# A change to a kernel

A Trainium2 kernel in Tile. Each change is traced through the code before it is run; then its result is given, and at the end why.

## The inputs

The reference program's inputs, by name, type and shape:

~~~text
L0_attn_x: float32 [16, 256, 256]
L0_attn_nu_log: float32 [32]
L0_attn_theta_log: float32 [32]
L0_attn_B_re: float32 [32, 256]
L0_attn_B_im: float32 [32, 256]
L0_attn_C_re: float32 [256, 32]
L0_attn_C_im: float32 [256, 32]
L0_attn_D: float32 [256]
L0_ffn_proj1: float32 [1024, 256]
L0_ffn_proj1_bias: float32 [1024]
L0_ffn_proj2: float32 [256, 1024]
L0_ffn_proj2_bias: float32 [256]
L0_ffn_gate_w: float32 [256, 8]
L1_attn_Wq: float32 [256, 3072]
L1_attn_Wkv_a: float32 [256, 128]
L1_attn_kv_norm_w: float32 [64]
L1_attn_Wkv_b: float32 [64, 4096]
L1_attn_Wo: float32 [2048, 256]
L1_ffn_base_w: float32 [256, 256]
L1_ffn_base_b: float32 [256]
L1_ffn_router_w: float32 [8, 256]
L1_ffn_router_b: float32 [8]
L1_ffn_lora_A: float32 [8, 256, 16]
L1_ffn_lora_B: float32 [8, 16, 256]
~~~

## The kernel

This version passes the check below. Parts that the changes do not touch are left out, as marked.

~~~python
import math
from contextlib import ExitStack
import numpy as np
import concourse.bass as bass
import concourse.tile as tile
from concourse import mybir
from concourse.masks import make_causal_mask, make_identity
from concourse._compat import with_exitstack
F32 = mybir.dt.float32
I32 = mybir.dt.int32
AF = mybir.ActivationFunctionType
ALU = mybir.AluOpType
AX = mybir.AxisListType
PSUM = bass.MemoryType.PSUM
P = 128
B, S, D = 16, 256, 256
NTOK = B * S
CH = 512
NCH = NTOK // CH
TPC = CH // P
NST = 32
FF = 1024
NFC = FF // P
NH = 16
NPAIR = NH // 2
NOPE, ROPE, VD, KVL = 128, 64, 128, 64
HR = ROPE // 2
NE, LR = 8, 16
LN_EPS = 1e-5
RMS_EPS = 1.1920928955078125e-07
LORA_SCALE = 32.0 / 16.0
BIG = 1e30
NWARM = 8
MAGIC = 12582912.0
@with_exitstack
def tile_two_layers(ctx: ExitStack, tc: tile.TileContext, d: dict, out: bass.AP):
    nc = tc.nc
    class InOrder:
        def __init__(self, engine):
            self.engine, self.last = engine, None
        def __getattr__(self, name):
            def call(*args, **kw):
                r = getattr(self.engine, name)(*args, **kw)
                if self.last is not None:
                    tc.add_manual_dep(
                        r.ins, self.last.name,
                        mybir.DependencyInfo(
                            mybir.DependencyClass.NoSync, mybir.DependencyReason.DATA
                        ),
                        reason="order",
                    )
                self.last = r.ins
                return r
            return call
    class Later:
        def __init__(self):
            self.todo, self.done, self.marks = [], 0, {}
        def mark(self, name):
            self.marks[name] = self.done + len(self.todo)
        def on(self, engine):
            later = self
            class Engine:
                def __getattr__(self, name):
                    return lambda *args, **kw: later.todo.append(
                        lambda: getattr(engine, name)(*args, **kw)
                    )
            return Engine()
        def write(self, n=None):
            if isinstance(n, str):
                n = self.marks[n] - self.done
            n = len(self.todo) if n is None else n
            for f in self.todo[:n]:
                f()
            del self.todo[:n]
            self.done += n
    pe = InOrder(nc.tensor)
    const = ctx.enter_context(tc.tile_pool(name="const", bufs=1))
    xpool = ctx.enter_context(tc.tile_pool(name="xres", bufs=1))
    w1 = ctx.enter_context(tc.tile_pool(name="w1", bufs=1))
    x_dram = d["x"].rearrange("b s d -> (b s) d")
    out_dram = out.rearrange("b s d -> (b s) d")
    X = []
    for ch in range(NCH):
        xt = xpool.tile([P, TPC, D], F32, tag=f"x{ch}", name=f"x{ch}")
        X.append(xt)
    def load_x(ch, e=nc.sync):
        e.dma_start(
            X[ch], x_dram[ch * CH : (ch + 1) * CH, :].rearrange("(j p) e -> p j e", p=P)
        )
    ident = const.tile([P, P], F32, tag="ident", name="ident")
    make_identity(nc, ident)
    mhalf = const.tile([P, TPC], F32, tag="mhalf", name="mhalf")
    nc.gpsimd.memset(mhalf, -0.5)
    phalf = const.tile([P, 1], F32, tag="phalf", name="phalf")
    nc.gpsimd.memset(phalf, 0.5)
    halfpi = const.tile([P, 1], F32, tag="halfpi", name="halfpi")
    nc.gpsimd.memset(halfpi, math.pi / 2)
    rot_q = const.tile([P, 2, S], F32, tag="rot_q", name="rot_q")
    kmask = const.tile([P, 32], F32, tag="kmask", name="kmask")
    rope_k = const.tile([P, 3, TPC, HR], F32, tag="rope_k", name="rope_k")
    desc = const.tile([P, TPC, NE], F32, tag="desc", name="desc")
    wlat = w1.tile([P, 2, NH, KVL], F32, tag="wlat", name="wlat")
    wrope = w1.tile([P, 2, NH // 4, 2, 4, HR], F32, tag="wrope", name="wrope")
    wkva = w1.tile([P, 2, P], F32, tag="wkva", name="wkva")
    wout = w1.tile([P, NPAIR, D], F32, tag="wout", name="wout")
    wmid = w1.tile([P, 2, P + NE], F32, tag="wmid", name="wmid")
    wbase = w1.tile([P, 2, D], F32, tag="wbase", name="wbase")
    wlb = w1.tile([P, D], F32, tag="wlb", name="wlb")
    bb_bc = w1.tile([P, D], F32, tag="bb_bc", name="bb_bc")
    rb_bc = w1.tile([P, NE], F32, tag="rb_bc", name="rb_bc")
    kvw_bc = w1.tile([P, KVL], F32, tag="kvw_bc", name="kvw_bc")
    def spread_rope(wraw, g):
        for c in range(2):
            for r in range(2):
                g.tensor_copy(
                    wrope[:, c, :, r, :, :],
                    wraw[c][:, :, HR * r : HR * r + HR].rearrange("p (g h) f -> p g h f", h=4),
                )
# ... lines 119 to 134 left out
    def layer_norm(pool, src, dst, tag, v=nc.vector, g=nc.gpsimd, between=None):
        st = pool.tile([P, TPC, 6], F32, tag="ln_st", name=f"st_{tag}")
        mv = pool.tile([P, TPC, 2], F32, tag="ln_mv", name=f"mv_{tag}")
        ve = pool.tile([P, TPC], F32, tag="ln_ve", name=f"ve_{tag}")
        rs = pool.tile([P, TPC], F32, tag="ln_rs", name=f"rs_{tag}")
# ... lines 140 to 152 left out
    def transpose_rows(psum, ptag, src, dst, tag, a=nc.scalar, v=nc.vector):
        for c in range(2):
            ps = psum.tile([P, CH], F32, tag=ptag, name=f"tp_{tag}_{c}")
            for j in range(TPC):
                pe.transpose(
                    ps[:, j * P : (j + 1) * P], src[:, j, c * P : (c + 1) * P], ident
                )
            if c == 0:
                a.copy(dst[:, c, :], ps)
            else:
                v.tensor_copy(dst[:, c, :], ps)
    def bc(ap, n):
        return ap.unsqueeze(1).to_broadcast([ap.shape[0], n, ap.shape[1]])
    def bc_in(ap, n):
        return ap.unsqueeze(2).to_broadcast([ap.shape[0], ap.shape[1], n])
    sm1 = ctx.enter_context(tc.tile_pool(name="sm1", bufs=2))
    x1 = ctx.enter_context(tc.tile_pool(name="x1", bufs=2))
    ak = ctx.enter_context(tc.tile_pool(name="ak1", bufs=2))
    qm = ctx.enter_context(tc.tile_pool(name="qm1", bufs=2))
    qr = ctx.enter_context(tc.tile_pool(name="qr1", bufs=1))
    qp = ctx.enter_context(tc.tile_pool(name="q1", bufs=2))
# ... lines 174 to 178 left out
    def m1(name, shape):
        return place["pool"].tile(shape, F32, tag=place["tag"], name=name)
# ... lines 181 to 185 left out
    def norm_begin(ch, ve=ve, gp=gp):
        k = chunks[ch]
        st = sm1.tile([P, TPC, 6], F32, tag="ln_st", name=f"st_1_{ch}")
        k.mv = sm1.tile([P, TPC, 2], F32, tag="ln_mv", name=f"mv_1_{ch}")
        v = sm1.tile([P, TPC], F32, tag="ln_ve", name=f"ve_1_{ch}")
        k.rs = sm1.tile([P, TPC], F32, tag="ln_rs", name=f"rs_1_{ch}")
        for j in range(TPC):
            ve.bn_stats(st[:, j, :], X[ch][:, j, :])
        for j in range(TPC):
            ve.bn_aggr(k.mv[:, j, :], st[:, j, :])
        ve.tensor_scalar(v, k.mv[:, :, 1], LN_EPS, None, ALU.add)
        gp.tensor_tensor(k.rs, v, mhalf, ALU.pow)
    def norm_end(ch):
        k = chunks[ch]
        k.xn = x1.tile([P, TPC, D], F32, tag="xn", name=f"xn1_{ch}", bufs=1)
        for j in range(TPC):
            ve.tensor_scalar(
                k.xn[:, j, :], X[ch][:, j, :], k.mv[:, j, 0:1], k.rs[:, j : j + 1],
                ALU.subtract, ALU.mult,
            )
    def transpose_chunk(ch):
        k = chunks[ch]
        k.xnT = x1.tile([P, 2, CH], F32, tag="xnT", name=f"xnT1_{ch}")
        for c in range(2):
            ps = m1(f"tp_1_{ch}_{c}", [P, CH])
            for j in range(TPC):
                pe.transpose(ps[:, j * P : (j + 1) * P], k.xn[:, j, c * P : (c + 1) * P], ident)
            ac.copy(k.xnT[:, c, :], ps)
    def kv_begin(ch):
# ... lines 215 to 222 left out
        k.row = ak.tile([P, TPC, P], F32, tag="row", name=f"row_{ch}")
        k.tmp = tmp = ak.tile([P, 3, TPC, KVL], F32, tag="tmp", name=f"tmp_{ch}", bufs=1)
        sq, ra, rb = tmp[:, 0], tmp[:, 1], tmp[:, 2]
        ss = sm1.tile([P, TPC], F32, tag="ss", name=f"ss_{ch}")
        k.rk = sm1.tile([P, TPC], F32, tag="rk", name=f"rk_{ch}")
# ... lines 228 to 238 left out
    def kv_end(ch):
        k = chunks[ch]
        sq = k.tmp[:, 0]
        ve.tensor_tensor(sq, k.pkv[:, :, 0:KVL], bc_in(k.rk, KVL), ALU.mult)
        ve.tensor_tensor(k.row[:, :, 0:KVL], sq, bc(kvw_bc, TPC), ALU.mult)
    def key_chunk(ch):
        k = chunks[ch]
        pk = m1(f"pk_{ch}", [P, CH])
        for j in range(TPC):
            pe.transpose(pk[:, j * P : (j + 1) * P], k.row[:, j, :], ident)
        k.kT = ak.tile([P, CH], F32, tag="kT", name=f"kT_{ch}")
        ac.copy(k.kT, pk)
    def router_chunk(ch):
        k = chunks[ch]
        lg = sm1.tile([P, TPC, NE], F32, tag="lg", name=f"lg_{ch}")
        mid = ak.tile([P, TPC, P], F32, tag="tmp", name=f"mid_{ch}", bufs=1)
# ... lines 255 to 267 left out
        def t3(name):
            return sm1.tile([P, TPC, NE], F32, tag=name, name=f"{name}_{ch}")
        def t2(name):
            return sm1.tile([P, TPC], F32, tag=name, name=f"{name}_{ch}")
        def first_max(l, n, between=None):
            m, fm, eq, oh = t2(f"m{n}"), t2(f"fm{n}"), t3(f"eq{n}"), t3(f"oh{n}")
            ve.tensor_reduce(m, l, AX.X, ALU.max)
            if between:
                between(m)
            ve.tensor_tensor(eq, l, bc_in(m, NE), ALU.is_equal)
            ve.tensor_tensor(eq, eq, desc, ALU.mult)
            ve.tensor_reduce(fm, eq, AX.X, ALU.max)
            ve.tensor_tensor(oh, desc, bc_in(fm, NE), ALU.is_equal)
            return m, oh
        ex = t3("ex")
        def exps(m):
            ve.tensor_tensor(ex, lg, bc_in(m, NE), ALU.subtract)
            ac.activation(ex, ex, AF.Exp)
# ... lines 286 to 300 left out
    G = 4
    NG = NH // G
    NQ = S // 32
    SCALE = 1.0 / math.sqrt(NOPE + ROPE)
# ... lines 305 to 307 left out
    def query_mm(n, t):
        q = groups[n]
        ch, g = divmod(n, NG)
        k = chunks[ch]
        if t == 0:
            q.qg = qp.tile([P, CH // 32, G, 32], F32, tag="qg", name=f"qg_{n}")
            q.rot = qr.tile([P, 2, CH], F32, tag="qrot", name=f"qrot_{n}")
            q.mul, q.ps = [None, None], [None] * 4
        q.ps[t] = ps = m1(f"pq_{n}_{t}", [P, CH])
        for c in range(2):
            if t < 2:
                w = wrope[:, c, g, t, :, :].rearrange("p h f -> p (h f)")
            else:
                h0 = g * G + 2 * (t - 2)
                w = wlat[:, c, h0 : h0 + 2, :]
            pe.matmul(ps, w, k.xnT[:, c, :], start=(c == 0), stop=(c == 1))
    def query_mul(n, t):
        q = groups[n]
        q.mul[t] = m = qm.tile([P, 2, CH], F32, tag="qmul", name=f"qmul_{n}_{t}")
        for r in range(2):
            ve.tensor_tensor(
                m[:, r, :].rearrange("p (b s) -> p b s", b=2),
                q.ps[t].rearrange("p (b s) -> p b s", b=2),
                bc(rot_q[:, r, :], 2), ALU.mult,
            )
    def query_lat(n, t):
        q = groups[n]
        for hh in range(2):
            ac.mul(
                q.qg[0:64, :, 2 * (t - 2) + hh, :],
                q.ps[t][64 * hh : 64 * hh + 64, :].rearrange("p (a q) -> p a q", q=32), SCALE,
            )
    def query_rot(n):
        q = groups[n]
        m0, m1_ = q.mul
        gp.tensor_tensor(q.rot[:, 0, :], m0[:, 0, :], m1_[:, 1, :], ALU.subtract)
        gp.tensor_tensor(q.rot[:, 1, :], m1_[:, 0, :], m0[:, 1, :], ALU.add)
    def query_move(n):
        q = groups[n]
        for r in range(2):
            for h in range(G):
                sp.dma_start(
                    q.qg[64 + 32 * r : 96 + 32 * r, :, h, :],
                    q.rot[32 * h : 32 * h + 32, r, :].rearrange("p (a q) -> p a q", q=32),
                )
    with ExitStack() as l0:
        w0 = l0.enter_context(tc.tile_pool(name="w0", bufs=1))
        sm = l0.enter_context(tc.tile_pool(name="sm0", bufs=3))
        a2 = l0.enter_context(tc.tile_pool(name="a0", bufs=2))
        hpool = l0.enter_context(tc.tile_pool(name="h0", bufs=10))
        banks_r = l0.enter_context(tc.tile_pool(name="ps0r", bufs=1, space=PSUM))
        banks_f = l0.enter_context(tc.tile_pool(name="ps0f", bufs=1, space=PSUM))
        def bank_of(shape, tag, name):
            pool = banks_f if tag[0] == "f" else banks_r
            return pool.tile(shape, F32, tag=tag, name=name)
        class Ring:
            def __init__(self, *names):
                self.names, self.n = names, 0
            def tile(self, shape, dtype, tag, name):
                self.n += 1
                return bank_of(shape, self.names[(self.n - 1) % len(self.names)], name)
        FIRST = 3
# ... lines 370 to 372 left out
        wraw = [qm.tile([P, NH, ROPE], F32, tag="qmul", name=f"wraw{c}") for c in range(2)]
        p1T = w0.tile([P, 2, FF], F32, tag="p1T", name="p1T")
        p2T = w0.tile([P, NFC, D], F32, tag="p2T", name="p2T")
        b1 = w0.tile([P, NFC], F32, tag="b1", name="b1")
        b2_bc = w0.tile([P, D], F32, tag="b2_bc", name="b2_bc")
        d_bc = w0.tile([P, D], F32, tag="d_bc", name="d_bc")
        bst = w0.tile([P, D], F32, tag="bst", name="bst")
        cst = w0.tile([P, D], F32, tag="cst", name="cst")
        sgn = w0.tile([P, 3], F32, tag="sgn", name="sgn")
        par = w0.tile([P, 2], F32, tag="par", name="par")
# ... lines 383 to 386 left out
        def load_p1(e, f0, f1):
            e.dma_start(p1T[:, :, f0:f1], p1d[:, :, f0:f1])
# ... lines 389 to 403 left out
        for ch in range(2, NCH):
            load_x(ch)
        load_layer1(wraw)
        def norm0(ch, between=None):
            xn = a2.tile([P, TPC, D], F32, tag="xn", name=f"xn0_{ch}")
            layer_norm(sm, X[ch], xn, f"0_{ch}", v0, g0, between)
            return xn
        def turn0(ch, xn):
            xnT = a2.tile([P, 2, CH], F32, tag="xnT", name=f"xnT0_{ch}")
            if ch == 1:
                transpose_rows(ps_mm, "mm", xn, xnT, f"0_{ch}", a0, v0)
            else:
                transpose_rows(ps_mm, "mm", xn, xnT, f"0_{ch}")
            return xnT
# ... lines 418 to 421 left out
        def exp_of(x, n, tag):
            t = [w0.tile([P, n], F32, tag=f"e{tag}{i}", name=f"e{tag}{i}") for i in range(5)]
            ki = w0.tile([P, n], I32, tag=f"e{tag}k", name=f"e{tag}k")
# ... lines 425 to 442 left out
        def tiny(name, n=1):
            return w0.tile([P, n], F32, tag=name, name=name)
# ... lines 445 to 477 left out
        bT = w0.tile([P, 2, 2 * NST], F32, tag="bT", name="bT")
        bsc = w0.tile([P, D], F32, tag="bsc", name="bsc")
        pv.tensor_scalar(bsc[0 : 2 * NST, :], bst[0 : 2 * NST, :], gs[0 : 2 * NST], None, ALU.mult)
        later.mark("gain")
        rot = w0.tile([P, 8, 2], F32, tag="rot", name="rot")
        u = tiny("u")
        f = tiny("f")
        def unit(k):
            c, s = rot[:, k, 0:1], rot[:, k, 1:2]
            pv.tensor_tensor(u, c, c, ALU.mult)
            pv.scalar_tensor_tensor(f, s, s, u, ALU.mult, ALU.add)
            pv.tensor_scalar(f, f, -0.5, 1.5, ALU.mult, ALU.add)
            pv.tensor_scalar(rot[:, k, :], rot[:, k, :], f, None, ALU.mult)
# ... lines 491 to 500 left out
        ct = w0.tile([P, S], F32, tag="ct", name="ct")
        stb = w0.tile([P, S], F32, tag="stb", name="stb")
        dtmp = w0.tile([P, 2, S // 2], F32, tag="dtmp", name="dtmp")
# ... lines 504 to 516 left out
        sns = w0.tile([P, S], F32, tag="sns", name="sns")
        pv.tensor_scalar(sns, stb, sgn[:, 1:2], -1.0, ALU.mult, ALU.mult)
        decay = w0.tile([P, S], F32, tag="decay", name="decay")
# ... lines 520 to 522 left out
        def turn_b():
            psb = ps_mm.tile([P, 2, 2 * NST], F32, tag="mm", name="psb")
            for c in range(2):
                pe.transpose(
                    psb[:, c, :], bsc[0 : 2 * NST, c * P : (c + 1) * P], ident[0 : 2 * NST, 0 : 2 * NST]
                )
            a0.copy(bT, psb)
        csc = w0.tile([P, D], F32, tag="csc", name="csc")
        pv.tensor_scalar(csc, cst, sgn[:, 1:2], None, ALU.mult)
        HG = 4
        folds = {}
        def fold_load(g):
            hs = slice(g * HG, (g + 1) * HG)
            big = qp.tile([P, 2, HG, D], F32, tag="qg", name=f"wqn_wo{g}")
            small = qm.tile([P, 2, HG, KVL], F32, tag="qmul", name=f"wkb_wvb{g}")
            wqn, wo, wkb, wvb = big[:, 0], big[:, 1], small[:, 0], small[:, 1]
            nc.sync.dma_start(wqn, d["wq_nopeT"][hs].rearrange("h p e -> p h e"))
            nc.sync.dma_start(wkb, d["wkb_T"][:, hs, :])
            nc.sync.dma_start(wvb, d["wvb_T"][:, hs, :])
            nc.sync.dma_start(
                wo, d["Wo"][g * HG * P : (g + 1) * HG * P, :].rearrange("(h p) e -> p h e", p=P)
            )
            folds[g] = wqn, wo, wkb, wvb
        def fold_keys(g, ring, v):
            wqn, wo, wkb, wvb = folds[g]
            hs = slice(g * HG, (g + 1) * HG)
            psq = ring.tile([P, 2, HG // 2, 2, KVL], F32, tag="mm", name=f"psq{g}")
            for h in range(HG):
                for c in range(2):
                    pe.matmul(
                        psq[:, c, h // 2, h % 2, :], wqn[:, h, c * P : (c + 1) * P],
                        wkb[:, h, :], start=True, stop=True,
                    )
            v.tensor_copy(wlat[:, :, hs, :], psq.rearrange("p c a b f -> p c (a b) f"))
        def fold_values(g, ring, a):
            wqn, wo, wkb, wvb = folds[g]
            prs = slice(g * HG // 2, (g + 1) * HG // 2)
            pso = ring.tile([P, HG // 2, D], F32, tag="mm", name=f"pso{g}")
            for h in range(HG):
                pe.matmul(
                    pso[64 * (h % 2) : 64 * (h % 2) + 64, h // 2, :], wvb[:, h, :],
                    wo[:, h, :], start=True, stop=True,
                )
            a.copy(wout[:, prs, :], pso)
        def fold_heads(g):
            fold_load(g)
            fold_keys(g, ps_mm, nc.vector)
            fold_values(g, ps_mm, nc.scalar)
        def hidden(ch, xnT, hT, n=NFC):
            for fc in range(len(hT), len(hT) + n):
                ph = ps_mm.tile([P, CH], F32, tag="mm", name=f"ph_{ch}_{fc}")
                for c in range(2):
                    pe.matmul(
                        ph, p1T[:, c, fc * P : (fc + 1) * P], xnT[:, c, :],
                        start=(c == 0), stop=(c == 1),
                    )
                ht = hpool.tile([P, CH], F32, tag="hT", name=f"hT_{ch}_{fc}")
                a0.activation(ht, ph, AF.Gelu, bias=b1[:, fc : fc + 1])
                hT.append(ht)
            return hT
        def swapped(dst, src):
            for b in range(2):
                for r in range(2):
                    i, o = 64 * b + 32 * (1 - r), 64 * b + 32 * r
                    v0.tensor_tensor(
                        dst[o : o + 32, :], src[i : i + 32, :], sns[i : i + 32, :], ALU.mult
                    )
        def recur_mm(ch, xnT, ring):
            pb = ring.tile([P, S], F32, tag="mm", name=f"pb_{ch}")
            for c in range(2):
                for b in range(2):
                    pe.matmul(
                        pb[64 * b : 64 * b + 64, :], bT[:, c, :],
                        xnT[:, c, b * S : (b + 1) * S], start=(c == 0), stop=(c == 1),
                    )
            return pb
        def recur_in(ch, pb):
            v = a2.tile([P, S], F32, tag="v", name=f"v_{ch}")
            w = a2.tile([P, S], F32, tag="w", name=f"w_{ch}")
            v0.tensor_tensor(v, pb, ct, ALU.mult)
            swapped(w, pb)
            return v, w
        def recur_scan(ch, v, w, ve, ge):
            ge.tensor_tensor(v, v, w, ALU.add)
            g = a2.tile([P, S], F32, tag="g", name=f"g_{ch}")
            ve.tensor_tensor_scan(g, decay, v, 0.0, ALU.mult, ALU.add)
            return g
        def recur_out(ch, g, w, ve, ge):
            swapped(w, g)
            h = a2.tile([P, S], F32, tag="hs", name=f"hs_{ch}")
            ve.tensor_tensor(h, g, ct, ALU.mult)
            ge.tensor_tensor(h, h, w, ALU.subtract)
            return h
        def recur(ch, xnT):
            v, w = recur_in(ch, recur_mm(ch, xnT, ps_mm))
            g = recur_scan(ch, v, w, nc.vector, nc.gpsimd)
            return recur_out(ch, g, w, nc.vector, nc.gpsimd)
        def mix_mm(ch, jp, hT, e):
            pf = ps_f.tile([P, 2, D], F32, tag="pf", name=f"pf_{ch}_{jp}")
            for fc in range(NFC):
                for j2 in range(2):
                    cols = slice((2 * jp + j2) * P, (2 * jp + j2 + 1) * P)
                    e.matmul(
                        pf[:, j2, :], hT[fc][:, cols], p2T[:, fc, :],
                        start=(fc == 0 and j2 == 0), stop=(fc == NFC - 1),
                        skip_group_check=True,
                    )
            return pf
        def mix(ch, jp, hT, silu=True, v=nc.vector, a=nc.scalar):
            pf = mix_mm(ch, jp, hT, pe)
            zf = a2.tile([P, 2, D], F32, tag="zf", name=f"zf_{ch}_{jp}", bufs=3)
            v.tensor_tensor(zf, pf, bc(b2_bc, 2), ALU.add)
            if ch and silu:
                a.activation(zf, zf, AF.Silu)
            return zf
        def direct(ch, xn, g=nc.gpsimd):
            t = a2.tile([P, TPC, D], F32, tag="dx", name=f"dx_{ch}")
            dx = [t[:, 2 * b : 2 * b + 2, :] for b in range(2)]
            for b in range(2):
                g.tensor_tensor(dx[b], xn[:, 2 * b : 2 * b + 2, :], bc(d_bc, 2), ALU.mult)
            return dx if ch < FIRST or ch == NCH - 1 else t
        def outs(ch, h, dx, v=nc.vector, ring=ps_y):
            py = [
                ring.tile([P, 2, D], F32, tag="py", name=f"py_{ch}_{b}") for b in range(2)
# ... lines 647 to 656 left out
        def finish0(ch, jp, dx, zf, e=nc.gpsimd):
            js = slice(2 * jp, 2 * jp + 2)
            e.tensor_tensor(dx[jp], dx[jp], zf, ALU.mult)
            e.tensor_tensor(X[ch][:, js, :], X[ch][:, js, :], dx[jp], ALU.add)
        FH, DH = FF // 2, D // 2
# ... lines 662 to 665 left out
        def a1(r, c):
            return p1T[:, c, FH * r : FH * (r + 1)]
        def b2(k, n):
            return p2T[:, 4 * k : 4 * k + 4, DH * n : DH * (n + 1)]
        def fast_weights1():
            w12 = x1.tile([P, 2, FH], F32, tag="xnT", name="w12")
            w56 = x1.tile([P, 2, FH], F32, tag="xn", name="w56", bufs=1)
            fw.w = {1: w12[:, 0], 2: w12[:, 1], 5: w56[:, 0], 6: w56[:, 1]}
            fw.w[7] = ak.tile([P, FH], F32, tag="kT", name="w7")
# ... lines 675 to 681 left out
            x36 = ak.tile([P, 2, S], F32, tag="row", name="x36")
            x417 = ak.tile([P, 3, S], F32, tag="tmp", name="x417", bufs=1)
            fw.x = {3: x36[:, 0], 4: x417[:, 0], 1: x417[:, 1]}
            fw.x6 = [x36[:, 1], w0.tile([P, S], F32, tag="bst", name="x6")]
            fw.x7 = [x417[:, 2], w0.tile([P, S], F32, tag="bsc", name="x7")]
            misc = qr.tile([P, 2, CH], F32, tag="qrot", name="misc")
            fw.f = misc[:, 0, :].rearrange("p (i s) -> p i s", i=2)
            fw.db = misc[:, 1, 0:DH]
        def fast_weights2():
            t12 = x1.tile([P, 2, 4, DH], F32, tag="xnT", name="t12")
            fw.t = {1: t12[:, 0], 2: t12[:, 1]}
            fw.t[3] = ak.tile([P, 4, DH], F32, tag="row", name="t3")
            fw.t[4] = ak.tile([P, 4, DH], F32, tag="kT", name="t4")
            g = g0
            g.tensor_tensor(fw.t[1], b2(0, 1), b2(0, 0), ALU.subtract)
            g.tensor_tensor(fw.t[2], b2(1, 1), fw.t[1], ALU.subtract)
            g.tensor_tensor(fw.t[4], fw.t[2], b2(1, 0), ALU.subtract)
            g.tensor_tensor(fw.t[3], b2(1, 1), b2(0, 1), ALU.subtract)
            g.tensor_tensor(fw.db, b2_bc[:, DH:D], b2_bc[:, 0:DH], ALU.subtract)
        def fast_tokens(ch, xnT, which, ps=None):
            b = lambda c, t: xnT[:, c, S * t : S * (t + 1)]
            p = lambda c, t: b(c, t) if ps is None else ps[:, S * t : S * (t + 1)]
            x = {**fw.x, 6: fw.x6[ch % 2], 7: fw.x7[ch % 2]}
            how = {
                4: (p(1, 0), b(0, 0), ALU.subtract), 3: (b(0, 1), p(1, 1), ALU.subtract),
                1: (b(0, 0), p(1, 1), ALU.add), 6: (p(0, 0), b(0, 1), ALU.add),
                7: (p(1, 0), b(1, 1), ALU.add),
            }
            for m in which:
                v0.tensor_tensor(x[m], *how[m])
        steps = {}
        def hid(q, bank, m, first):
            for ii in range(2):
                fc = 2 * q.h + ii
                pe.matmul(
                    bank[:, ii, :], fw.w[m][:, fc * P : (fc + 1) * P], q.xs[m],
                    start=first and ii == 0, stop=m not in (3, 4), skip_group_check=True,
                )
        def hid_a(t, xnT):
# ... lines 721 to 728 left out
            c4 = hpool.tile([P, 2, S], F32, tag="hT", name=f"c4_{t}")
# ... lines 730 to 734 left out
        def gelu(q, k, a, src):
            for ii in range(2):
                fc = 4 * k + 2 * q.h + ii
                a0.activation(a[:, ii, :], src[:, ii, :], AF.Gelu, bias=b1[:, fc : fc + 1])
        def hid_c(t):
            q = steps[t]
            hid(q, q.r[0], 5, False)
            hid(q, q.r[1], 2, False)
            for n, key in ((0, (1, 0)), (1, (0, 1))):
                q.a[key] = a = hpool.tile([P, 2, S], F32, tag="hT", name=f"a{key[0]}{key[1]}_{t}")
                gelu(q, key[1], a, q.r[n])
        def hid_e(t):
            q = steps[t]
            hid(q, q.r[1], 6, False)
            hid(q, q.r[0], 7, False)
            q.a[1, 1] = hpool.tile([P, 2, S], F32, tag="hT", name=f"a11_{t}")
            for n, key in ((1, (1, 1)), (0, (0, 0))):
                v0.tensor_tensor(q.a[key], fw.f, q.r[n], ALU.subtract)
                gelu(q, key[1], q.a[key], q.a[key])
        def sums(t, part=3):
            q = steps[t]
            a = q.a
            if part & 2:
                q.s = {n: hpool.tile([P, 2, S], F32, tag="hT", name=f"s{n}_{t}") for n in (1, 2)}
                g0.tensor_tensor(q.s[1], a[1, 0], a[1, 1], ALU.add)
                g0.tensor_tensor(a[1, 0], a[0, 0], a[1, 0], ALU.subtract)
                q.s[3] = a[1, 0]
            if part & 1:
                g0.tensor_tensor(q.s[2], q.s[1], a[0, 0], ALU.subtract)
        def sum4(t):
            q = steps[t]
            g0.tensor_tensor(q.a[0, 1], q.a[0, 1], q.s[2], ALU.subtract)
            q.s[4] = q.a[0, 1]
        def out_bank(ch, n):
            return bank_of([P, 2, 2, DH], f"f{n}", f"f{n}_{ch}")
        def prod(q, bank, z, left, right, first=False):
            for ii in range(2):
                for j2 in range(2):
                    pe.matmul(
                        bank[:, z, j2, :], left[:, ii, j2 * P : (j2 + 1) * P],
                        right[:, 2 * q.h + ii, :],
                        start=first and q.h == 0 and ii == 0 and j2 == 0,
                        stop=q.h == 1 and ii == 1, skip_group_check=True,
                    )
        outs_of = {}
        def out_a(t):
            q = steps[t]
            if q.h == 0:
                outs_of[t // 2] = [out_bank(t // 2, n) for n in range(3)]
            f = outs_of[t // 2]
            prod(q, f[0], 0, q.a[0, 1], b2(1, 0), True)
            prod(q, f[0], 1, q.a[0, 0], b2(0, 0))
            prod(q, f[1], 0, q.a[1, 1], fw.t[4], True)
        def out_b(t):
            q, f = steps[t], outs_of[t // 2]
            prod(q, f[2], 0, q.s[1], fw.t[1], True)
            prod(q, f[2], 1, q.s[3], fw.t[3])
        def out_c(t):
            q, f = steps[t], outs_of[t // 2]
            if q.h == 0:
                f.append(out_bank(t // 2, 3))
            prod(q, f[3], 0, q.s[2], fw.t[2], True)
            prod(q, f[3], 1, q.s[4], b2(1, 1))
        class Out:
            pass
        def zf_early(ch):
            o, f = Out(), outs_of[ch]
            o.dx = [fw.dx[ch][:, 2 * b : 2 * b + 2, :] for b in range(2)]
            o.z = [
                a2.tile([P, 2, D], F32, tag="zf", name=f"zf_{ch}_{t}", bufs=3) for t in range(2)
            ]
            o.u = w0.tile([P, 2, DH], F32, tag="dtmp", name=f"u_{ch}")
            o.u3 = w0.tile([P, 2, DH], F32, tag="stb", name=f"u3_{ch}")
            o.p5 = w0.tile([P, 2, DH], F32, tag="cst", name=f"p5_{ch}")
# ... lines 809 to 812 left out
        def zf_mid(ch, o):
            f = outs_of[ch]
            v0.tensor_tensor(o.u, o.u, f[3][:, 0], ALU.add)
            v0.tensor_tensor(o.u3, o.u, f[2][:, 1], ALU.add)
            v0.tensor_tensor(o.z[1][:, :, 0:DH], o.u3, f[1][:, 0], ALU.subtract)
        def zf_late(ch, o, e):
            e.tensor_tensor(o.u, o.u, o.p5, ALU.add)
            e.tensor_tensor(o.z[1][:, :, DH:D], o.u3, o.p5, ALU.add)
        def zf_last(ch, o):
            f = outs_of[ch]
            v0.tensor_tensor(o.z[0][:, :, DH:D], o.u, f[3][:, 1], ALU.add)
        X_RING = Ring("x")
        XF_RING = Ring("x", "f3")
        class Norm:
            pass
        def norm_stats(ch):
            n = Norm()
            st = sm.tile([P, TPC, 6], F32, tag="ln_st", name=f"st_0_{ch}")
            mv = sm.tile([P, TPC, 2], F32, tag="ln_mv", name=f"mv_0_{ch}")
            ve = sm.tile([P, TPC], F32, tag="ln_ve", name=f"ve_0_{ch}")
            n.rs = sm.tile([P, TPC], F32, tag="ln_rs", name=f"rs_0_{ch}")
            n.nm = w0.tile([P, TPC], F32, tag="nm0", name=f"nm_0_{ch}")
# ... lines 835 to 842 left out
        def norm_rows(ch, n):
            xn = a2.tile([P, TPC, D], F32, tag="xn", name=f"xn0_{ch}")
            for j in range(TPC):
                a0.activation(xn[:, j, :], X[ch][:, j, :], AF.Identity, bias=n.nm[:, j : j + 1])
                a0.activation(xn[:, j, :], xn[:, j, :], AF.Copy, scale=n.rs[:, j : j + 1])
            return xn
        def middle(ch, xn, xnT, norm2, fill, out1):
# ... lines 850 to 855 left out
            xn2 = norm_rows(ch + 1, norm2)
            out_a(t - 1) if prev else fill.write(8)
            v, w = recur_in(ch, recur_mm(ch, xnT, X_RING))
            hid_c(t)
            out_b(t - 1) if prev else fill.write(4)
            g = recur_scan(ch, v, w, v0, g0)
            if prev:
# ... lines 863 to 865 left out
            xnT2 = a2.tile([P, 2, CH], F32, tag="xnT", name=f"xnT0_{ch + 1}")
            def turn_half(c):
                ps = X_RING.tile([P, CH], F32, tag="mm", name=f"tp_0_{ch + 1}_{c}")
                for j in range(TPC):
                    pe.transpose(
                        ps[:, j * P : (j + 1) * P], xn2[:, j, c * P : (c + 1) * P], ident
                    )
                a0.copy(xnT2[:, c, :], ps)
                return ps
# ... lines 875 to 882 left out
            else:
                fill.write()
                o = out1
                o.z.append(a2.tile([P, 2, D], F32, tag="zf", name=f"zf_{ch - 1}_1", bufs=3))
# ... lines 887 to 905 left out
            sum4(t - 1)
            norm3 = norm_stats(ch + 2) if more else None
            outs(ch, h, [dx[:, 2 * b : 2 * b + 2, :] for b in range(2)], v0, XF_RING)
            finish0(ch - 1, 0, o.dx, o.z[0], g0)
# ... lines 910 to 912 left out
        def start():
            xn = a2.tile([P, TPC, D], F32, tag="xn", name="xn0_0")
            xnT = a2.tile([P, 2, CH], F32, tag="xnT", name="xnT0_0")
            st = sm.tile([P, TPC, 6], F32, tag="ln_st", name="st_0_0")
            mv = sm.tile([P, TPC, 2], F32, tag="ln_mv", name="mv_0_0")
            ve = sm.tile([P, TPC], F32, tag="ln_ve", name="ve_0_0")
            rs = sm.tile([P, TPC], F32, tag="ln_rs", name="rs_0_0")
            hT = [hpool.tile([P, CH], F32, tag="hT", name=f"hT_0_{fc}") for fc in range(NFC)]
            X0 = X[0]
            def warm():
                ps = ps_mm.tile([P, CH], F32, tag="mm", name="warm")
                for z in range(NWARM):
                    pe.matmul(ps[:, 0:P], ident, ident, start=True, stop=True)
            def stats(js):
                for j in js:
                    v0.bn_stats(st[:, j, :], X0[:, j, :])
                    v0.bn_aggr(mv[:, j, :], st[:, j, :])
                if js[-1] % 2:
                    z = slice(js[-1] - 1, js[-1] + 1)
                    v0.tensor_scalar(ve[:, z], mv[:, z, 1], LN_EPS, None, ALU.add)
                    g0.tensor_tensor(rs[:, z], ve[:, z], mhalf[:, z], ALU.pow)
            def apply(js):
                for j in js:
                    v0.tensor_scalar(
                        xn[:, j, :], X0[:, j, :], mv[:, j, 0:1], rs[:, j : j + 1],
                        ALU.subtract, ALU.mult,
                    )
            def turn(js):
                ps = ps_mm.tile([P, 2, 2 * P], F32, tag="mm", name=f"tp_0_0_{js[0]}")
                for c in range(2):
                    for j2, j in enumerate(js):
                        pe.transpose(
                            ps[:, c, j2 * P : (j2 + 1) * P], xn[:, j, c * P : (c + 1) * P], ident
                        )
                return ps
            def keep(js, ps):
                v0.tensor_copy(xnT[:, :, js[0] * P : (js[1] + 1) * P], ps)
            def hide(js, f0, f1):
                z = slice(js[0] * P, (js[1] + 1) * P)
                for fc in range(f0, f1):
                    ph = ps_mm.tile([P, 2 * P], F32, tag="mm", name=f"ph_0_{fc}_{js[0]}")
                    for c in range(2):
                        pe.matmul(
                            ph, p1T[:, c, fc * P : (fc + 1) * P], xnT[:, c, z],
                            start=(c == 0), stop=(c == 1),
                        )
                    a0.activation(hT[fc][:, z], ph, AF.Gelu, bias=b1[:, fc : fc + 1])
# ... lines 960 to 1019 left out
        for ch in range(FIRST, NCH - 1):
            xn, xnT, norm2, o = middle(ch, xn, xnT, norm2, fill, o)
        ch = NCH - 1
# ... lines 1023 to 1049 left out
        g = a2.tile([P, S], F32, tag="g", name=f"g_{ch}")
# ... lines 1051 to 1062 left out
        query_rot(0)
        query_move(0)
        for jp in range(2):
            finish0(ch - 1, jp, z6.dx, z6.z[jp], v0)
# ... lines 1067 to 1074 left out
        query_mul(1, 0)
        query_mm(1, 1)
        query_mul(1, 1)
        finish0(ch, 1, dx, zf, g0)
        query_rot(1)
        query_mm(1, 2)
        query_lat(1, 2)
    place.update(
        pool=ctx.enter_context(tc.tile_pool(name="ps_m1", bufs=5, space=PSUM)), tag="m1"
    )
    ps_sc = ctx.enter_context(tc.tile_pool(name="ps_sc", bufs=3, space=PSUM))
    a2 = ctx.enter_context(tc.tile_pool(name="a1", bufs=2))
    pp = ctx.enter_context(tc.tile_pool(name="p1", bufs=2))
    fix = ctx.enter_context(tc.tile_pool(name="fix1", bufs=1))
    dp = ctx.enter_context(tc.tile_pool(name="far1", bufs=3, space=bass.MemoryType.DRAM))
    def mid_chunk(ch):
        k = chunks[ch]
        pmT = m1(f"pmT_{ch}", [P, CH])
        for j in range(TPC):
            pe.transpose(pmT[:, j * P : (j + 1) * P], k.mg[:, j, :], ident)
        k.mT = a2.tile([P, CH], F32, tag="mT", name=f"mT_{ch}", bufs=1)
        ac.copy(k.mT, pmT)
    def gate_begin(ch, jp):
        k = chunks[ch]
        if jp == 0:
            k.g2 = a2.tile([P, TPC, D], F32, tag="g2", name=f"g2_{ch}")
        pg = m1(f"pg_{ch}_{jp}", [P, 2, D])
        for j2 in range(2):
            cols = slice((2 * jp + j2) * P, (2 * jp + j2 + 1) * P)
            for c in range(2):
                pe.matmul(
                    pg[:, j2, :], k.xnT[:, c, cols], wbase[:, c, :],
                    start=(c == 0), stop=False,
                )
            pe.matmul(pg[:, j2, :], k.mT[:, cols], wlb, start=False, stop=True)
        k.h = a2.tile([P, 2, D], F32, tag="h", name=f"h_{ch}_{jp}", bufs=1)
        ve.scalar_tensor_tensor(k.h, pg, 0.5, bc(bb_bc, 2), ALU.mult, ALU.add)
        ac.activation(k.g2[:, 2 * jp : 2 * jp + 2, :], k.h, AF.Tanh)
    def gate_end(ch, jp):
        k = chunks[ch]
        g = k.g2[:, 2 * jp : 2 * jp + 2, :]
        ve.scalar_tensor_tensor(g, g, 1.0, k.h, ALU.add, ALU.mult)
    PACK = (((7, 0), (6, 256)), ((5, 0), (4, 192), (3, 384)), ((2, 0), (1, 96), (0, 192)))
    WID = [P if a < 4 else S for a in range(NQ)]
    OFF = [sum(WID[:a]) for a in range(NQ)]
    nc.gpsimd.memset(kmask, 0.0)
    for h in range(G):
        nc.gpsimd.affine_select(
            out=kmask[32 * h : 32 * h + 32, :], in_=kmask[32 * h : 32 * h + 32, :],
            compare_op=ALU.is_ge, fill=-BIG, base=0, pattern=[[-1, 32]], channel_multiplier=1,
        )
    NPR = 2
    prs = [fix.tile([P, sum(WID)], F32, tag=f"pr{n}", name=f"pr{n}") for n in range(NPR)]
    for t in prs:
        for a in range(NQ):
            w = 32 * (a + 1)
            if w < WID[a]:
                gp.memset(t[:, OFF[a] + w : OFF[a] + WID[a]], 0.0)
    class Unit:
        def __init__(self, i):
            self.i = i
            self.ch, r = divmod(i, 2 * NG)
            self.g, self.b = divmod(r, 2)
            self.n = f"{self.ch}_{self.g}_{self.b}"
            self.pr = prs[i % NPR]
    def score_pack(u, pi):
        k, b, pack = chunks[u.ch], u.b, PACK[pi]
        if pi == 0:
            u.nm = sm1.tile([P, NQ], F32, tag="nm", name=f"nm_{u.n}", bufs=3)
            u.sr = sm1.tile([P, NQ], F32, tag="sr", name=f"sr_{u.n}", bufs=3)
        qg = groups[u.i // 2].qg
        sc = ps_sc.tile([P, CH], F32, tag="sc", name=f"sc_{u.n}_{pi}")
        for a, o in pack:
            pe.matmul(
                sc[:, o : o + 32 * (a + 1)], qg[:, b * NQ + a, :, :].rearrange("p h q -> p (h q)"),
                k.kT[:, b * S : b * S + 32 * (a + 1)], start=True, stop=True,
            )
        ends = [o + 32 * (a + 1) for a, o in pack]
        step = ends[1] - ends[0]
        n = len(pack)
        assert ends == [ends[0] + step * z for z in range(n)]
        if ends[0] - 32 + step * n <= CH:
            diag = sc[:, ends[0] - 32 : ends[0] - 32 + step * n].rearrange("p (n s) -> p n s", n=n)[:, :, 0:32]
        else:
            diag = sc[:, ends[0] - step : ends[-1]].rearrange("p (n s) -> p n s", n=n)[:, :, step - 32 : step]
        ve.tensor_tensor(diag, diag, bc(kmask, n), ALU.add)
        for a, o in pack:
            ve.tensor_reduce(
                u.nm[:, a : a + 1], sc[:, o : o + 32 * (a + 1)], AX.X, ALU.max, negate=True
            )
        for a, o in pack:
            w = 32 * (a + 1)
            ac.activation(
                u.pr[:, OFF[a] : OFF[a] + w], sc[:, o : o + w], AF.Exp,
                bias=u.nm[:, a : a + 1], accum_out=u.sr[:, a : a + 1],
            )
    def normalise(u, packs):
        blocks = [a for pi in packs for a, _ in PACK[pi]]
        lo, hi = min(blocks), max(blocks) + 1
        ve.reciprocal(u.sr[:, lo:hi], u.sr[:, lo:hi])
        for a in blocks:
            v = u.pr[:, OFF[a] : OFF[a] + 32 * (a + 1)]
            gp.tensor_scalar(v, v, u.sr[:, a : a + 1], 1.0, ALU.mult, ALU.mult)
    THIRDS = ((0, 0), (4, 0), (4, 4))
    def turn(u, z):
        if z == 1:
            u.turned = pp.tile([P, 4, 3, P], F32, tag="turned", name=f"turned_{u.n}", bufs=2)
        a0, k0 = THIRDS[z]
        o, w = OFF[a0], WID[a0]
        ve.transpose(
            u.turned[:, :, z, :].rearrange("p k (a q) -> p a k q", q=32),
            u.pr[:, o : o + 4 * w].rearrange("p (a k s) -> p a k s", a=4, s=32)[
                :, :, k0 : k0 + 4, :
            ],
        )
    def send(u):
        u.far = dp.tile([4, 32, G, 3, P], F32, tag="far", name=f"far_{u.n}", bufs=3)
        for h in range(G):
            sp.dma_start(
                u.far[:, :, h, :, :].rearrange("k s z q -> s k z q"),
                u.turned[32 * h : 32 * h + 32, :, :, :],
            )
    def new_pT(u):
        u.pT = pp.tile([P, G, 3, P], F32, tag="pT", name=f"pT_{u.n}", bufs=4)
    def fetch(u):
        new_pT(u)
        sp.dma_start(u.pT, u.far.rearrange("k s h z q -> (k s) h z q"))
    def turn_here(u, z):
        if z == 1:
            new_pT(u)
        a0, k0 = THIRDS[z]
        pt = m1(f"pt_{u.n}_{z}", [P, CH])
        for y in range(4):
            o = OFF[a0] + y * WID[a0] + 32 * k0
            pe.transpose(pt[:, y * P : (y + 1) * P], u.pr[:, o : o + P], ident)
        for y, e in ((0, ac.copy), (2, ve.tensor_copy)):
            e(
                u.pT[:, :, z, 32 * y : 32 * y + 64].rearrange("p h (a q) -> p a h q", q=32),
                pt[:, y * P : (y + 2) * P].rearrange("p (a h q) -> p a h q", a=2, h=G),
            )
    def values(u, e=None):
        k, b = chunks[u.ch], u.b
        av = m1(f"av_{u.n}", [P, 2, S])
        for p2 in range(2):
            for kb in range(2):
                for hh in range(2):
                    h = 2 * p2 + hh
                    pe.matmul(
                        av[64 * hh : 64 * hh + 64, p2, P * kb : S].rearrange(
                            "p (z s) -> p z s", s=P
                        ),
                        k.row[:, 2 * b + kb, 0:KVL],
                        u.pT[:, h, 2:3, :] if kb else u.pT[:, h, 0:2, :],
                        start=(kb == 0), stop=(kb == 1),
                    )
        if b == 0:
            k.attT.append(a2.tile([P, 2, CH], F32, tag="attT", name=f"attT_{u.n}", bufs=6))
        (e or ac.copy)(k.attT[u.g][:, :, b * S : (b + 1) * S], av)
    def finish_mm(ch, j, p0, p1):
        k = chunks[ch]
        if p0 == 0:
            if ch == NCH - 1 and j < 3:
                k.po[j] = ps_sc.tile([P, CH], F32, tag="sc", name=f"po_{ch}_{j}")
            else:
                k.po[j] = m1(f"po_{ch}_{j}", [P, CH])
        for p in range(p0, p1):
            pe.matmul(
                k.po[j][:, 0:D], k.attT[p // 2][:, p % 2, j * P : (j + 1) * P], wout[:, p, :],
                start=(p == 0), stop=(p == NPAIR - 1),
            )
    def finish_out(ch, j, last=False):
        k = chunks[ch]
        tag, bufs = (("o", 2), ("o", 2), ("h", 1), ("tmp", 1))[j if last else 0]
        o = a2.tile([P, D], F32, tag=tag, name=f"o_{ch}_{j}", bufs=bufs)
        ve.tensor_tensor(o, k.po[j][:, 0:D], k.g2[:, j, :], ALU.mult)
        (ve if last else gp).tensor_tensor(o, o, X[ch][:, j, :], ALU.add)
        t0 = ch * CH + j * P
        (sp if last else gp).dma_start(out_dram[t0 : t0 + P, :], o)
    PER = 2 * NG
    LAST = NCH * PER
    FINISH = (3, 4, 5, 7)
    units = [Unit(i) for i in range(LAST)]
    for i in range(LAST):
        ch, r = divmod(i, PER)
        odd = i % 2 == 1
        u, w = units[i], units[i - 1] if i else None
        here = w is not None and w.i >= LAST - 2
        n = (i + 3) // 2 if odd else (i + 2) // 2
        n = n if n < len(groups) else None
        more = ch + 1 < NCH
        last = ch - 1 if ch and r in FINISH else None
        if 2 <= i:
            fetch(units[i - 2])
        score_pack(u, 0)
        if w:
            normalise(w, (2,))
        if r == 1:
            gate_end(ch, 0)
        if r == 2:
            gate_end(ch, 1)
            if more and ch:
                norm_end(ch + 1)
        if r == 5 and more:
            kv_end(ch + 1)
        if w:
            for z in (1, 2):
                turn_here(w, z) if here else turn(w, z)
        if r == 0:
            mid_chunk(ch)
        if r == 7 and more:
            key_chunk(ch + 1)
        if n is not None:
            query_mm(n, 0 if odd else 3)
            if not odd:
                query_lat(n, 3)
        score_pack(u, 1)
        if odd and n is not None:
            query_mm(n, 1)
            query_mul(n, 0)
        if w:
            if here:
                turn_here(w, 0)
            else:
                turn(w, 0)
                send(w)
        if not odd:
            if n is not None:
                query_move(n)
            if i >= 4:
                values(units[i - 4])
                values(units[i - 3])
        score_pack(u, 2)
        normalise(u, (0, 1))
        if odd and n is not None:
            query_mm(n, 2)
            query_mul(n, 1)
            query_rot(n)
            query_lat(n, 2)
        if r < 2:
            gate_begin(ch, r)
        if r == 0 and more and ch:
            norm_begin(ch + 1)
        if r == 2 and more:
            transpose_chunk(ch + 1)
        if r == 4 and more:
            kv_begin(ch + 1)
        if r == 6 and more:
            router_chunk(ch + 1)
        if last is not None:
            j = FINISH.index(r)
            finish_mm(last, j, 0, NPAIR)
            finish_out(last, j)
    ch = NCH - 1
    u0, u1 = units[LAST - 2], units[LAST - 1]
    normalise(u1, (2,))
    turn_here(u1, 1)
    turn_here(u1, 2)
    values(units[LAST - 4])
    values(units[LAST - 3], ve.tensor_copy)
    values(u0)
    turn_here(u1, 0)
    for j in range(TPC):
        finish_mm(ch, j, 0, 6)
    values(u1, ve.tensor_copy)
    for j in range(TPC):
        finish_mm(ch, j, 6, NPAIR)
        finish_out(ch, j, last=True)
def _layout(v):
    def deint(w):
        return w[..., 0::2], w[..., 1::2]
    cat = np.concatenate
    a = {"x": v["L0_attn_x"]}
    a["par"] = np.stack([np.tile(v["L0_attn_nu_log"], 4), np.tile(v["L0_attn_theta_log"], 4)], 1)
    br, bi = v["L0_attn_B_re"], v["L0_attn_B_im"]
    a["B_stack"] = cat([br, bi, bi, br], 0)
    cr, ci = v["L0_attn_C_re"].T, v["L0_attn_C_im"].T
    a["C_stack"] = np.stack([cat([cr, ci, cr, ci], 0), cat([ci, cr, ci, cr], 0)], 0)
    a["D"] = v["L0_attn_D"]
    a["proj1T"] = v["L0_ffn_proj1"].T
    a["proj1_b"] = v["L0_ffn_proj1_bias"].reshape(NFC, P).T
    a["proj2T"] = v["L0_ffn_proj2"].T
    a["proj2_b"] = v["L0_ffn_proj2_bias"]
    wq = v["L1_attn_Wq"].reshape(D, NH, NOPE + ROPE)
    a["wq_nopeT"] = wq[:, :, :NOPE].transpose(1, 2, 0)
    r1, r2 = deint(wq[:, :, NOPE:])
    a["wq_rope"] = cat([r1, r2], 2)
    sw = cat([r2, r1], 2)
    a["wq_swap"] = cat([sw[:, 1::2], sw[:, 0::2]], 2)
    wa = v["L1_attn_Wkv_a"]
    a["wkv_a"] = cat([wa[:, :KVL], *deint(wa[:, KVL:])], 1)
    a["kv_norm_w"] = v["L1_attn_kv_norm_w"]
    wb = v["L1_attn_Wkv_b"].reshape(KVL, NH, NOPE + VD)
    a["wkb_T"] = wb[:, :, :NOPE].transpose(2, 1, 0)
    a["wvb_T"] = wb[:, :, NOPE:].transpose(2, 1, 0)
    a["Wo"] = v["L1_attn_Wo"]
    a["base_wT"] = v["L1_ffn_base_w"].T
    a["base_b"] = v["L1_ffn_base_b"]
    a["w_mid"] = cat([v["L1_ffn_lora_A"].transpose(1, 0, 2).reshape(D, NE * LR), v["L1_ffn_router_w"].T], 1)
    a["router_b"] = v["L1_ffn_router_b"]
    a["lora_B"] = v["L1_ffn_lora_B"].reshape(NE * LR, D)
    f4 = np.float32
    sg = np.ones((P, 3), f4)
    sg[96:128, 0] = -1.0
    sg[32:64, 1] = sg[96:128, 1] = -1.0
    sg[:, 2] = -1.0
    a["signs"] = sg
    freqs = (1.0 / f4(10000.0) ** (np.arange(0, ROPE, 2, dtype=f4) / f4(ROPE))).astype(f4)
    ang = np.arange(S, dtype=f4)[:, None] * freqs[None, :]
    cos, sin = np.cos(ang).astype(f4), np.sin(ang).astype(f4)
    scale = f4(1.0 / math.sqrt(NOPE + ROPE))
    one = np.ones((KVL, S), f4)
    cc, ss = cat([cos.T, cos.T], 0), cat([-sin.T, sin.T], 0)
    a["rope_q"] = np.stack([cat([one, cc], 0), cat([cc, one], 0), cat([ss, ss], 0)], 1) * scale
    rk = np.stack([cos, -sin, sin], 0).reshape(3, S // P, P, HR)
    a["rope_k"] = np.tile(rk, (1, TPC * P // S, 1, 1)).transpose(2, 0, 1, 3)
    a["desc"] = np.broadcast_to(np.arange(NE, 0, -1, dtype=f4), (P, TPC, NE))
    return {n: np.ascontiguousarray(z) for n, z in a.items()}
def kernel(**inputs):
    import concourse.bacc as _bacc
    from concourse.bass_utils import run_bass_kernel_spmd as _run
    nc = _bacc.Bacc("TRN2", target_bir_lowering=False, num_devices=1)
    laid = _layout({n: np.asarray(z) for n, z in inputs.items()})
    arrays, args = {}, {}
    for name, a in laid.items():
        arrays[f"in_{name}_dram"] = a
        args[name] = nc.dram_tensor(
            f"in_{name}_dram", a.shape, mybir.dt.from_np(a.dtype), kind="ExternalInput"
        ).ap()
    out = nc.dram_tensor("out_0_dram", (B, S, D), F32, kind="ExternalOutput").ap()
    with tile.TileContext(nc) as tc:
        tile_two_layers(tc, args, out)
    r = _run(nc, [arrays], core_ids=[0])
    return r.results[0]["out_0_dram"]
~~~

## The check

Each version is built for the chip and then run in the instruction-level simulator with its race detector on. The run must end, and the outputs must be finite and agree with the reference within bounds. A version can fail by a data race, a semaphore race, a deadlock, NaN or inf, wrong values, a read of memory that it has not written, or a refusal by the build. The simulator fills memory that was never written with NaN and refuses most reads of bytes that still belong to an earlier tile. Tile gives a tile its slot at its first write; tiles of one tag take their slots in the order in which the code first writes them, while other ready work may be reordered; a deadlock over slots is found when the kernel is built. The race detector takes semaphore waits and drains, with what follows from them, as order. Queue order serves between TensorE's matmuls and transposes, except in the row-tile case below; on another engine it does not order a compute instruction's write after an earlier compute instruction's read, whatever the distance. It also counts as data races, when nothing orders them, two engines on one PSUM bank and 32-partition quadrant, reads included; two matmuls from different row tiles of one tiling mode into one bank and quadrant; and two Pool instructions in which different Q7 cores both read or both write the same 16 partitions, the cores being counted from each operand's start partition. A wait on an engine's compute instruction covers its earlier compute instructions. Most reads of SBUF or PSUM bytes last written under another tensor's name are refused, padding included.

## Change 1, to the kernel above

~~~diff
--- before.py
+++ after.py
@@ -1276,6 +1276,10 @@
                 norm_end(ch + 1)
         if r == 5 and more:
             kv_end(ch + 1)
+        if i == LAST - 1:
+            finish_mm(last, 3, 0, NPAIR)
+            finish_out(last, 3)
+            last = None
         if w:
             for z in (1, 2):
                 turn_here(w, z) if here else turn(w, z)
@@ -1291,6 +1295,8 @@
         if odd and n is not None:
             query_mm(n, 1)
             query_mul(n, 0)
+        if i == 2:
+            query_move(n)
         if w:
             if here:
                 turn_here(w, 0)
@@ -1298,7 +1304,7 @@
                 turn(w, 0)
                 send(w)
         if not odd:
-            if n is not None:
+            if n is not None and i != 2:
                 query_move(n)
             if i >= 4:
                 values(units[i - 4])
@@ -1327,14 +1333,16 @@
     ch = NCH - 1
     u0, u1 = units[LAST - 2], units[LAST - 1]
     normalise(u1, (2,))
+    finish_mm(ch, 0, 0, 4)
+    values(units[LAST - 4])
+    finish_mm(ch, 1, 0, 4)
     turn_here(u1, 1)
     turn_here(u1, 2)
-    values(units[LAST - 4])
     values(units[LAST - 3], ve.tensor_copy)
     values(u0)
     turn_here(u1, 0)
     for j in range(TPC):
-        finish_mm(ch, j, 0, 6)
+        finish_mm(ch, j, 4 if j < 2 else 0, 6)
     values(u1, ve.tensor_copy)
     for j in range(TPC):
         finish_mm(ch, j, 6, NPAIR)
~~~

### Trace

1. The hunks in order.
 - Hunk 1: at i == LAST - 1, `finish_mm(last, 3, 0, NPAIR)` and `finish_out(last, 3)` run before the turns, and `last` becomes None. Touches one `m1` bank, one "o" slot, X, g2 and `out`.
 - Hunks 2 and 3: at i == 2, `query_move(n)` runs before `turn(w, 0); send(w)` and not after. Touches `qrot`, `qg` and the sp DMA order.
 - Hunk 4: after the loop, p 0..3 of finish j = 0 and 1 come first, taking two "sc" banks. `values(units[LAST - 4])` precedes `turn_here(u1, 1)`. The later `finish_mm` starts at 4 for j < 2.

2. Constants: NCH = 8, NG = 4, PER = 8, LAST = 64. Hunk 1 fires at i = 63, where ch = 7 and r = 7. `last = ch - 1 if ch and r in FINISH else None` gives 6, and FINISH.index(7) = 3, so j = 3 is the old argument. With `last = None` the closing block is skipped once. Chunk 6 rows are therefore finished exactly once.

3. Is chunk 6's attT complete there? Its units are 48..55. Even i writes `values(units[i - 4])` and `values(units[i - 3])`, so 54 and 55 are written at i = 58. Has a newer tile taken a slot? attT tiles number 24..27 for chunk 6 and 28..31 for chunk 7, with bufs=6. Number 30 replaces number 24, and is first written by values(60), after the loop. At i = 63 only 28 and 29 have been written (values 56 at i = 60, 58 at i = 62), in the slots of 22 and 23. All four operands are live.

4. Can the earlier `po_6_3` bank make a cycle? At i = 62, n = 32 equals len(groups) (8 × 4), hence None, and `here` needs w.i >= 62 while w is 61. The m1 tiles just before are av_58 and av_59, emptied by copies written earlier. PE can get a bank; the vector multiply then waits on PE matmuls already written. Nothing earlier in either order needs a later turn.

5. `finish_out` at 63: "o" has two buffers, freed by earlier output DMAs. g2 has two buffers, holding chunks 6 and 7, and nothing allocates a third. The vector reads of po then Pool reads of o cross engines, and Tile writes those waits. Pool operands all start at partition 0, so each Q7 core keeps its own 16 partitions.

6. Hunk 2 at i = 2: n = (2+2)//2 = 2. Who made rot_2? At i = 1, n = (1+3)//2 = 2, and that trip writes `query_mul(n, 0)`, `query_mul(n, 1)`, `query_rot(n)` and `query_lat(n, 2)`. Both halves of rot are written before the move. `and i != 2` prevents a second move; i = 0 still moves group 1.

7. Does the qg slot hold? qg_2 replaces qg_0 (bufs=2), and its first write is `query_lat(2, 2)` at i = 1, after `score_pack(u, 2)` of unit 1, the last reader of group 0. The move writes partitions 64..127, while query_lat writes 0..63. The reader is unit 4. qrot (bufs=1) is next written for group 3 at i = 3, after the moves in code order.

8. Could the sp order lock? Order is now fetch(0), eight moves, send(1). The moves need Pool's rot and the freed qg, neither of which depends on send(1) or `turn(w, 0)` of unit 1. fetch(1) comes at i = 3, after send(1). The Trainium skill's DMA page says queue placement does not order dependent DMAs; these touch different tiles, and far's write and read are tracked by Tile.

9. Hunk 4: p 0..3 read attT[p // 2], that is 0 and 1. Units 56..59 fill them, by i = 62. For j = 0 and 1 the columns are tokens 0..255, already present. p = 4, 5 read attT[2], written by values(60) and values(61), both before the later loop. p = 6, 7 follow values(63). Each p occurs once per j: 0-3, 4-5, 6-7.

10. Banks: po_7_0 and po_7_1 take the sc slots of unit 63's packs 0 and 1, whose reductions and exps are written already. po_7_2 takes the third. `if p0 == 0` is not met for p0 = 4, so `k.po[j]` survives. Could transposes between break the open sum? The Trainium skill's PSUM page limits `first_mm` clearing to its own bank and quadrants; turn_here and av use m1 banks. start occurs only at p = 0.

11. Tail m1 order: av_60, pt1, pt2, av_61, av_62, pt0, po_7_3, av_63. With five banks, pt0, po_7_3 and av_63 reuse av_60, pt1 and pt2, whose copies precede them. No slot waits on a later reader. Initial `k.po` is in unseen lines, but the first assignments remain in order 0..3.

12. pT has four buffers: 60 (fetch at i = 62), 61 (fetch at i = 63), 62, 63. pT_63 replaces pT_59, read at i = 62. values(60) needs send(60) from i = 61, which is earlier, so moving it ahead of the turns blocks nothing.

13. Weighing: no fault is found on the printed lines. The riskiest new access is the partial sum in po_7_0 and po_7_1 reading attT early; `values(units[i - 3])` at i = 62 closes it, with separate sc banks. The forecast is a pass.

Verdict before the run: it passes the check (chance of passing: 95 in 100).

### Result

The version passed the check. It also gave the right result on a Trainium2 chip.

## Why change 1 passed

A near version read memory that it had not written, or went out of bounds:

~~~text
RuntimeError: Attempt to read data for sbuf tensor qg_1_2228 (id: 328) accessed memory that's potentially conflicting with
  - wqn_wo3_893 (line 536, id: 146)
~~~

From that version to this one:

~~~diff
--- before.py
+++ after.py
@@ -1305,5 +1305,5 @@
                 send(w)
         if not odd:
-            if n is not None and i > 2:
+            if n is not None and i != 2:
                 query_move(n)
             if i >= 4:
~~~

The easiest place to break is the guard on the second `query_move(n)`. The change writes group 2's move earlier, under `if i == 2:`, so the later call must skip that one trip and keep all others. `if n is not None and i != 2:` does this.

At i = 0, n = (0 + 2) // 2 = 1, so this call is the only printed one that moves group 1; before the loop only `query_move(0)` is printed. `query_lat` fills qg partitions 0 to 63 and `query_move` fills 64 to 127.

The near version's `i > 2` also dropped i = 0. The upper half of qg_1 was then never written, and units 2 and 3 read it as `qg[:, b * NQ + a, :, :]`. Tag "qg" has two slots, shared with the `wqn_wo{g}` tiles, so old bytes lay there. The message names `qg_1` and `wqn_wo3`. The deciding rule, a refused read of bytes that still belong to an earlier tile, comes from the check and the message.

The early move at i = 2 is sound because `query_rot(n)` for n = 2 is written at i = 1. The version passed the check and was right on a chip.

The trace in hindsight. Step 6 decided it: "`and i != 2` prevents a second move; i = 0 still moves group 1." That is the trip the near version lost. Step 7 gives the two partition halves that make the move necessary, but no step says what the missing move would leave in the slot. Step 13 ranks another access as riskiest; no run printed here tests that ranking.

Two steps are loose. Step 7 names unit 4 as the reader of group 2, while units 4 and 5 both read it. Step 13 credits `values(units[i - 3])` at i = 62, which is unit 59 and fills columns 256 to 511; the columns 0 to 255 that j = 0 and 1 read in `attT[1]` come from `values(units[i - 4])`, unit 58, on the same trip.

Step 11 rested on the unseen start of `k.po`, and the pass shows it caused no harm. The result also settles steps 7 and 8: the slot and DMA orders built without deadlock. The trace named no fault.

To carry over. When one trip's call is moved earlier in a loop, list the trips the old guard served and check that the new guard drops only that trip, the first one included, where each call fills part of a reused tile.
